# A change to a kernel

A Trainium2 kernel in raw Bass. Each change is traced through the code before it is run; then its result is given, and at the end why.

## The inputs

From the reference program:

~~~python
kernel_name = 'mk_seq_postln_d1_jaxref_r4_aea2b0'
~~~

The reference program's inputs, by name, type and shape:

~~~text
L0_attn_x: float32 [8, 512, 256]
L0_attn_w_down_q: float32 [128, 256]
L0_attn_w_down_kv: float32 [128, 256]
L0_attn_w_up_q: float32 [1024, 128]
L0_attn_w_up_k: float32 [1024, 128]
L0_attn_w_up_v: float32 [1024, 128]
L0_attn_w_out: float32 [256, 1024]
L0_attn_ln_scale: float32 [256]
L0_attn_ln_bias: float32 [256]
L0_ffn_w1_w: float32 [1024, 256]
L0_ffn_w1_s: float32 [1024]
L0_ffn_w2_w: float32 [1024, 256]
L0_ffn_w2_s: float32 [1024]
L0_ffn_h1_w: float32 [1024, 1024]
L0_ffn_h1_s: float32 [1024]
L0_ffn_h2_w: float32 [1024, 1024]
L0_ffn_h2_s: float32 [1024]
L0_ffn_w3_w: float32 [256, 1024]
L0_ffn_w3_s: float32 [256]
~~~

## The kernel

This version passes the check below. Parts that the changes do not touch are left out, as marked.

~~~python
from contextlib import ExitStack
import numpy as np
import concourse.bass as bass
from concourse import mybir
F32 = mybir.dt.float32
F32R = mybir.dt.float32r
I32 = mybir.dt.int32
ACT = mybir.ActivationFunctionType
ALU = mybir.AluOpType
AX = mybir.AxisListType
P = 128
NB, S, D = 8, 512, 256
H, DH = 16, 64
L = 128
F = 1024
TT = S // P
DT = D // P
FT = F // P
NG, GH = 4, 4
HP = H // 2
EPS = 1e-5
RSQRT_MAGIC = 1597463007.0
NEWTON = 3
LN_STEPS = 2 * TT + 2 + 4 * NEWTON + TT
PROLOGUE = ([("hT", 0), ("hT", 1), ("c", 0), ("c", 1)] + [("v", t, 0) for t in range(TT)]
            + [("qk", w, e, g) for g in range(2) for w in range(2) for e in range(2)])
PER_SEQ = {"hT": DT, "c": 2, "v": 2 * TT, "qk": 4 * NG, "rb": HP, "ot": DT, "ob": TT // 2}
def nth(b, key):
    what = key[0]
    at = {"v": lambda t, half: TT * half + t, "qk": lambda w, e, g: 4 * g + 2 * w + e}.get(what, lambda i: i)(*key[1:])
    return PER_SEQ[what] * b + (at + 1)
def qk(w, g):
    return [("qk", w, 0, g), ("qk", w, 1, g)]
SCHED = [
    ([], [("rb", 7)], [("oh", 0, 0), ("oh", 0, 1)]),
    ([("oh", 0, 2)], [("ot", 0)], [("oh", 1, 0), ("oh", 1, 1)]),
    ([("oh", 1, 2), ("ot", 1)], [("rb", 0)], []),
    ([], [("ob", 0)], [("ob", 1)]),
    (qk(0, 2), [("rb", 1)], []),
    (qk(1, 2), [("v", 0, 1)], [("v", 1, 1)]),
    ([("v", 2, 1)], [("rb", 2)], [("v", 3, 1)]),
    (qk(0, 3), [], []),
    (qk(1, 3), [("rb", 3)], [("hT", 0)]),
    ([("hT", 1)], [("c", 0)], [("c", 1)]),
    ([], [("rb", 4)], [("v", 0, 0)]),
    (qk(0, 0), [("v", 1, 0)], []),
    (qk(1, 0), [("rb", 5)], [("v", 2, 0)]),
    ([("v", 3, 0)], [], []),
    (qk(0, 1), [("rb", 6)], []),
    (qk(1, 1), [], []),
]
STEP = {
    "pe": "S0 T0 T1 m0 S1 V0 T2 m1 V1 T3 V2 m2 V3",
    "act": "C H0 H1 m0 E0 H2 m1 H3 E1 m2 R",
    "dve": "W X0 L0 l L1 I m0 l X1 L2 l m1 L3 l m2",
    "pool": "A R",
}
NPLACE = 3
OT = 4
LN_PIECE = 3
LN1_STEP, LN2_STEP = 5, 4
LN1_STEP, LN2_STEP = 1, 4
LN2_STORE, XR_LOAD = 7, 8
OF_PREV = [("rb", 7)] + [("oh", d, i) if i < 3 else ("ot", d) for d in range(2) for i in range(4)] + [("ob", 0), ("ob", 1)]
OF_NEXT = PROLOGUE
LAST_USE = [key for places in SCHED for place in places for key in place][-1]
SLOTS = 2 * GH
QK_READS = 4
WF_AT, WF_COLS = [], 0
for _cols in (DT * F, DT * F, FT * F, FT * F, FT * D):
    WF_AT.append((WF_COLS, _cols))
    WF_COLS += _cols
LO_MASK = 0xFFF
CHECKS = 8
CHUNK = WF_COLS // (NB * CHECKS)
NBK, NWH = 4, 4
BACK = TT // 2
def build(nc, x, w_dn, w_upq, w_upk, w_upv, w_o, ln_sb, rope, wf, s1, s2, sh1, sh2, s3, out):
    x1_dram = nc.dram_tensor("x1_dram", (NB, P, TT * D), F32, kind="Internal").ap()
    ident_sem = nc.alloc_semaphore("ident_built")
    with ExitStack() as keep:
        ident = keep.enter_context(nc.sbuf_tensor("ident", [P, P], F32))
        low_bits = keep.enter_context(nc.sbuf_tensor("low_bits", [P, CHUNK], I32))
        attention(nc, x, w_dn, w_upq, w_upk, w_upv, w_o, ln_sb, rope, x1_dram, ident, ident_sem, wf, low_bits)
        ffn(nc, x1_dram, wf, s1, s2, sh1, sh2, s3, out, ident, low_bits)
def layernorm(nc, dve, rows, dst, stats, mv, ve, y, t, chain, base):
    n = [0]
    wait_for = [0]
    def link(op, *args, last=False):
        if wait_for[0]:
            dve.wait_ge(chain, base + wait_for[0])
            wait_for[0] = 0
        op(*args).then_inc(chain, 1)
        n[0] += 1
        if last:
            wait_for[0] = n[0]
# ... lines 97 to 106 left out
    for _ in range(NEWTON):
# ... lines 108 to 114 left out
def all_of(steps):
    for _ in steps:
        pass
def attention(nc, x, w_dn, w_upq, w_upk, w_upv, w_o, ln_sb, rope, x1_dram, ident, ident_built, wf, low_bits):
    with ExitStack() as ctx:
        def sb(name, shape, dt=F32):
            return ctx.enter_context(nc.sbuf_tensor(name, shape, dt))
        def psum(name, shape):
            return ctx.enter_context(nc.psum_tensor(name, shape, F32))
        def sem(name):
            return ctx.enter_context(nc.semaphore(name))
        wdn = sb("wdn", [P, DT, 2 * L])
        wqk_hi = sb("wqk_hi", [P, 2, H * DH], F32R)
        wqk_lo = sb("wqk_lo", [P, 2, H * DH], F32R)
        wv_hi = sb("wv_hi", [P, H * DH], F32R)
        wv_lo = sb("wv_lo", [P, H * DH], F32R)
        wo = sb("wo", [P, HP, D])
        lnsb = sb("lnsb", [P, 2, DT])
        cs = sb("cs", [P, 2, S])
        xn = sb("xn", [P, TT, D])
        xr = sb("xr", [P, TT, D])
        c_hi = sb("c_hi", [P, 2, S], F32R)
        c_lo = sb("c_lo", [P, 2, S], F32R)
        rq = sb("rq", [P, 2, S])
        rm = sb("rm", [P, 3, S])
        hl = sb("hl", [P, 2, 2, S], F32R)
        q_st = sb("q_st", [P, SLOTS, S], F32R)
        k_st = sb("k_st", [P, SLOTS, 2, S], F32R)
        v_st = sb("v_st", [P, TT, H, 2 * DH], F32R)
        ex = sb("ex", [P, 2, TT, S])
        pt_hi = sb("pt_hi", [P, 2, S], F32R)
        pt_lo = sb("pt_lo", [P, 2, S], F32R)
        ua = sb("ua", [P, S])
        ub = sb("ub", [P, S])
        at = sb("at", [P, HP, S])
        negmax = sb("negmax", [P, 2, TT])
        rsum = sb("rsum", [P, H, TT])
        rinv = sb("rinv", [P, H, TT])
        rinv_b = sb("rinv_b", [P, TT, 2, DH])
        ln_t = [sb(f"ln_{n}", s) for n, s in (("st", [P, TT, 6]), ("mv", [P, TT, 2]), ("ve", [P, TT]),
                                              ("y", [P, TT]), ("t", [P, TT]))]
        hT = sb("hT", [P, DT, S])
        chunk = sb("chunk", [P, CHUNK], I32)
        raw = at
        ps_s = psum("ps_s", [P, TT, S])
        ps_t = psum("ps_t", [P, 2, S])
        ps_v = psum("ps_v", [P, S])
        ps_m = psum("ps_m", [P, S])
        w_loaded = sem("w_loaded")
        up_loaded = [sem(f"up{i}_loaded") for i in range(3)]
        w_hi_done = sem("w_hi_done")
        w_lo_done = sem("w_lo_done")
        xn_loaded = sem("xn_loaded")
        xr_loaded = sem("xr_loaded")
        ln1_chain = sem("ln1_chain")
        ln2_chain = sem("ln2_chain")
        x1_stored = sem("x1_stored")
        ready = {what: sem(f"{what}_ready") for what in PER_SEQ}
        done = {what: sem(f"{what}_done") for what in PER_SEQ}
        c_hi_done = sem("c_hi_done")
        v_hi_done = sem("v_hi_done")
        rope_mul = sem("rope_mul")
        rope_add = sem("rope_add")
        rope_hi = sem("rope_hi")
        rope_lo = sem("rope_lo")
        parked = sem("parked")
        placed = [[sem(f"placed_{n}{s}") for s in range(2)] for n in "qk"]
        s_ready = sem("s_ready")
        max_done = sem("max_done")
        exp_done = sem("exp_done")
        t_ready = sem("t_ready")
        pt_hi_done = sem("pt_hi_done")
        pt_lo_done = sem("pt_lo_done")
        pv_done = sem("pv_done")
        pv_copied = sem("pv_copied")
        u_summed = sem("u_summed")
        rinv_done = sem("rinv_done")
        rinv_b_done = sem("rinv_b_done")
        chunk_loaded = sem("chunk_loaded")
        chunk_seen = sem("chunk_seen")
        park = [[nc.dram_tensor(f"park_{n}{i}", (P, 4 * S), F32, kind="Internal").ap() for i in range(2)] for n in "qk"]
        x_v = x.rearrange("b (t p) d -> b p t d", p=P)
        wf_chunks = wf.rearrange("p (c n) -> c p n", n=CHUNK).bitcast(I32)
        x1_v = x1_dram.rearrange("b p (t d) -> b p t d", t=TT)
        def seqs(eng, body, prologue, epilogue):
            prologue()
            body(0, first=True)
            with eng.Fori(1, NB - 1) as b:
                body(b)
            body(NB - 1, last=True)
            epilogue()
        def keys(h, place, first, last):
            for key in SCHED[h][place]:
                of = -1 if key in OF_PREV else 1 if key in OF_NEXT else 0
                if not (first and of < 0) and not (last and of > 0):
                    yield key, of
        block = ctx.enter_context(nc.Block())
        @block.sync
        def _(sp):
            def moves(b, w, g):
                sp.wait_ge(rope_lo, 2 * NG * b + (2 * g + w + 1))
                spot = park[w][g % 2]
                sp.dma_start(spot, hl[:].rearrange("p e a s -> p (e a s)").bitcast(F32)).then_inc(parked, 16)
                sp.wait_ge(parked, 32 * NG * b + 16 * (2 * g + w + 1))
                s0 = GH * (g % 2)
                blocks = spot.rearrange("(j r) (e a s) -> a e r j s", j=GH, a=2, e=2)
                both = spot.rearrange("(j r) (e z) -> e r j z", j=GH, e=2)
                for half in range(2):
                    for e in range(2):
                        r0 = 64 * half + 32 * e
                        if w == 0:
                            sp.dma_start(q_st[r0:r0 + 32, s0:s0 + GH, :].bitcast(F32),
                                         blocks[half, e]).then_inc(placed[w][g % 2], 16)
                        else:
                            sp.dma_start(k_st[r0:r0 + 32, s0:s0 + GH].rearrange("r j a s -> r j (a s)").bitcast(F32),
                                         both[e]).then_inc(placed[w][g % 2], 16)
            def load_xn(b):
                sp.dma_start(xn[:], x_v[b]).then_inc(xn_loaded, 16)
            def load_xr(b):
                sp.dma_start(xr[:], x_v[b]).then_inc(xr_loaded, 16)
            def prologue():
                sp.dma_start(xn[:], x_v[0]).then_inc(xn_loaded, 16)
                sp.dma_start(lnsb[:], ln_sb).then_inc(w_loaded, 16)
                sp.dma_start(wdn[:], w_dn.rearrange("(k p) n -> p k n", p=P)).then_inc(w_loaded, 16)
                for i, w in enumerate((w_upq, w_upk, w_upv)):
                    sp.dma_start(raw[:, 2 * i:2 * i + 2, :], w.rearrange("p (a s) -> p a s", s=S)).then_inc(up_loaded[i], 16)
                sp.dma_start(cs[:], rope).then_inc(w_loaded, 16)
                sp.dma_start(wo[:], w_o.rearrange("(k p) n -> p k n", p=P)).then_inc(w_loaded, 16)
                load_xr(0)
                sp.wait_ge(done["hT"], DT)
                load_xn(1)
                for g in range(2):
                    for w in range(2):
                        moves(0, w, g)
            def store_x1(b):
                sp.wait_ge(ln2_chain, LN_STEPS * (b + 1))
                sp.dma_start(x1_v[b], xr[:]).then_inc(x1_stored, 16)
            def body(b, first=False, last=False):
                for h in range(H):
                    if h % (H // CHECKS) == 0:
                        i = h // (H // CHECKS)
                        sp.wait_ge(chunk_seen, CHECKS * b + (i + 1))
                        sp.dma_start(chunk[:], wf_chunks[CHECKS * b + i]).then_inc(chunk_loaded, 16)
                    if h == 0 and not last and not first:
                        sp.wait_ge(done["hT"], DT * b + DT)
                        load_xn(b + 1)
                    if h == LN2_STORE and not first:
                        store_x1(b - 1)
                    if h == XR_LOAD and not first:
                        sp.wait_ge(x1_stored, 16 * b)
                        load_xr(b)
                    for place in range(NPLACE):
                        for key, of in keys(h, place, first, last):
                            if key[0] == "qk" and key[2] == 1:
                                moves(b + of, key[1], key[3])
            def epilogue():
                store_x1(NB - 1)
                sp.wait_ge(x1_stored, 16 * NB)
            seqs(sp, body, prologue, epilogue)
        @block.tensor
        def _(pe):
            before = [None]
            def misc(b, key):
                what = key[0]
                if what in ("oh", "ot"):
                    d = key[1]
                    i = OT - 1 if what == "ot" else key[2]
                    if what == "oh" and i == 0:
                        pe.wait_ge(done[before[0][1][0]], nth(*before[0]))
                        pe.wait_ge(done["rb"], HP * b + HP)
                    for p in range(HP // OT * i, HP // OT * (i + 1)):
                        ins = nc.tensor.matmul(ps_m[:], wo[:, p, d * P:(d + 1) * P], at[:, p, :],
# ... lines 287 to 291 left out
                if before[0]:
                    pe.wait_ge(done[before[0][1][0]], nth(*before[0]))
                before[0] = (b, key)
                what = key[0]
# ... lines 296 to 299 left out
                elif what == "c":
                    pe.wait_ge(done["hT"], DT * b + DT)
                    for k in range(DT):
                        ins = nc.tensor.matmul(ps_m[:], wdn[:, k, key[1] * L:(key[1] + 1) * L], hT[:, k, :],
                                               start=k == 0, stop=k == DT - 1)
                elif what == "v":
                    pe.wait_ge(done["c"], 2 * b + 2)
                    t, half = key[1], key[2]
                    lhs = (c_hi, c_hi, c_lo)
# ... lines 309 to 312 left out
                elif what == "qk":
                    pe.wait_ge(done["c"], 2 * b + 2)
                    w, e, g = key[1:]
                    col = (2 * g + e) * P
# ... lines 317 to 327 left out
                elif what == "ob":
                    pe.wait_ge(done["ot"], DT * b + DT)
                    for i in range(2):
                        t = 2 * key[1] + i
# ... lines 332 to 335 left out
            def scores(b, h, pair):
                slot, g = h % SLOTS, h // GH
                if pair == 0 and h % GH == 0:
                    for w in range(2):
                        pe.wait_ge(placed[w][g % 2], 16 * QK_READS * (NG // 2 * b + (g // 2 + 1)))
                if h > 0:
                    pe.wait_ge(exp_done, TT * H * b + TT * (h - 1) + 2 * pair + 2)
# ... lines 343 to 350 left out
            def transposes(b, h, kt):
                n = TT * h + kt
                if kt == 0:
                    pe.wait_ge(exp_done, TT * H * b + TT * (h + 1))
                if n >= 2:
                    pe.wait_ge(pt_lo_done, TT * H * b + n - 1)
                for t in range(TT):
                    ins = nc.tensor.transpose(ps_t[:, kt % 2, t * P:(t + 1) * P], ex[:, h % 2, t, kt * P:(kt + 1) * P], ident[:])
                ins.then_inc(t_ready, 1)
            def values(b, h, kt):
                if kt == 0:
                    pe.wait_ge(pv_copied, H * b + h)
                    if h == 0:
                        pe.wait_ge(done["v"], 2 * TT * b + TT)
                    if h == H // 2:
                        pe.wait_ge(done["v"], 2 * TT * b + 2 * TT)
                pe.wait_ge(pt_lo_done, TT * H * b + TT * h + kt + 1)
                nc.tensor.matmul(ps_v[:], v_st[:, kt, h, :], pt_hi[:, kt % 2, :], start=kt == 0, stop=False)
                nc.tensor.matmul(ps_v[:], v_st[:, kt, h, :], pt_lo[:, kt % 2, :], start=False,
                                 stop=kt == TT - 1).then_inc(pv_done, 1)
            def prologue():
                pe.wait_ge(ident_built, 2)
                pe.wait_ge(w_loaded, 64)
                pe.wait_ge(w_lo_done, 3)
                for key in PROLOGUE:
                    misc(0, key)
                scores(0, 0, 0)
                scores(0, 0, 1)
            def body(b, first=False, last=False):
                if not first:
                    before[0] = (b, LAST_USE)
                def place(h, i):
                    for key, of in keys(h, i, first, last):
                        misc(b + of, key)
                def next_scores(h, pair):
                    if h + 1 < H:
                        scores(b, h + 1, pair)
                    elif not last:
                        scores(b + 1, 0, pair)
                for h in range(H):
                    for tok in STEP["pe"].split():
                        i = int(tok[1])
                        {"S": lambda: next_scores(h, i), "T": lambda: transposes(b, h, i), "m": lambda: place(h, i),
                         "V": lambda: values(b, h, i)}[tok[0]]()
            def epilogue():
                for key in OF_PREV:
                    misc(NB - 1, key)
            seqs(pe, body, prologue, epilogue)
        @block.scalar
        def _(act):
            def exps(b, h, pair):
                act.wait_ge(max_done, 2 * H * b + (2 * h + pair + 1))
                for t in (2 * pair, 2 * pair + 1):
                    nc.scalar.activation(ex[:, h % 2, t, :], ps_s[:, t, :], ACT.Exp, bias=negmax[:, h % 2, t:t + 1],
                                         accum_out=rsum[:, h, t:t + 1]).then_inc(exp_done, 1)
            def pt_his(b, h, kt):
                n = TT * h + kt
                act.wait_ge(t_ready, TT * H * b + (n + 1))
                if n >= 2:
                    act.wait_ge(pv_done, TT * H * b + (n - 1))
                nc.scalar.activation(pt_hi[:, kt % 2, :], ps_t[:, kt % 2, :], ACT.Copy).then_inc(pt_hi_done, 1)
            def copy_pv(b, h):
                act.wait_ge(pv_done, TT * H * b + (TT * h + TT))
                act.wait_ge(done["rb"], HP * b + h // 2)
                r = DH * (h % 2)
                nc.scalar.activation(ua[r:r + DH, :], ps_v[0:DH, :], ACT.Copy)
                nc.scalar.activation(ub[r:r + DH, :], ps_v[DH:2 * DH, :], ACT.Copy).then_inc(pv_copied, 1)
            def rope_his(b, w, g):
                act.wait_ge(rope_add, 2 * NG * b + (2 * g + w + 1))
                act.wait_ge(parked, 32 * NG * b + 16 * (2 * g + w))
                nc.scalar.activation(hl[:, :, 0, :], rm[:, 0:2, :], ACT.Copy).then_inc(rope_hi, 1)
            def misc(b, key):
                what = key[0]
                if what in ("c", "v", "ot", "qk"):
                    act.wait_ge(ready[what], nth(b, key))
                if what == "c":
                    nc.scalar.activation(c_hi[:, key[1], :], ps_m[:], ACT.Copy).then_inc(c_hi_done, 1)
                elif what == "v":
                    t, half = key[1:]
                    nc.scalar.activation(v_st[:, t, half * (H // 2):(half + 1) * (H // 2), 0:DH],
                                         ps_m[:].rearrange("p (h d) -> p h d", d=DH), ACT.Copy).then_inc(v_hi_done, 1)
                elif what == "qk":
                    w, e, g = key[1:]
                    if e == 0:
                        act.wait_ge(rope_add, 2 * NG * b + (2 * g + w))
                    nc.scalar.activation(rq[:, e, :], ps_m[:], ACT.Copy).then_inc(done["qk"], 1)
                elif what == "ot":
                    nc.scalar.activation(hT[:, key[1], :], ps_m[:], ACT.Copy).then_inc(done["ot"], 1)
            def prologue():
                for key in PROLOGUE:
                    misc(0, key)
                    if key[0] == "qk" and key[2] == 1:
                        rope_his(0, key[1], key[3])
                exps(0, 0, 0)
                exps(0, 0, 1)
            def body(b, first=False, last=False):
                def place(h, i):
                    for key, of in keys(h, i, first, last):
                        misc(b + of, key)
                def next_exps(h, pair):
                    if h + 1 < H:
                        exps(b, h + 1, pair)
                    elif not last:
                        exps(b + 1, 0, pair)
                def rope(h):
                    for i in range(NPLACE):
                        for key, of in keys(h, i, first, last):
                            if key[0] == "qk" and key[2] == 1:
                                rope_his(b + of, key[1], key[3])
                def copy_prev(h):
                    if h > 0:
                        copy_pv(b, h - 1)
                    elif not first:
                        copy_pv(b - 1, H - 1)
                for h in range(H):
                    for tok in STEP["act"].split():
                        i = int((tok + "0")[1])
                        {"C": lambda: copy_prev(h), "H": lambda: pt_his(b, h, i), "m": lambda: place(h, i),
                         "E": lambda: next_exps(h, i), "R": lambda: rope(h)}[tok[0]]()
            def epilogue():
                copy_pv(NB - 1, H - 1)
                for key in OF_PREV:
                    misc(NB - 1, key)
            seqs(act, body, prologue, epilogue)
        @block.vector
        def _(dve):
            def maxes(b, h, pair):
                dve.wait_ge(s_ready, 2 * H * b + (2 * h + pair + 1))
                nc.vector.tensor_reduce(negmax[:, h % 2, 2 * pair:2 * pair + 2], ps_s[:, 2 * pair:2 * pair + 2, :],
                                        AX.X, ALU.max, negate=True).then_inc(max_done, 1)
            def pt_los(b, h, kt):
                dve.wait_ge(pt_hi_done, TT * H * b + (TT * h + kt + 1))
                nc.vector.tensor_tensor(pt_lo[:, kt % 2, :], ps_t[:, kt % 2, :], pt_hi[:, kt % 2, :].bitcast(F32),
                                        ALU.subtract).then_inc(pt_lo_done, 1)
            def rinvs(b, p):
                dve.wait_ge(exp_done, TT * H * b + TT * 2 * (p + 1))
                r = rinv[:, 2 * p:2 * p + 2, :]
                nc.vector.reciprocal(r, rsum[:, 2 * p:2 * p + 2, :]).then_inc(rinv_done, 1)
                dve.wait_ge(rinv_done, HP * b + (p + 1))
                nc.vector.tensor_copy(rinv_b[:], r.rearrange("p h t -> p t h").unsqueeze(3).broadcast_to([P, TT, 2, DH])
                                      ).then_inc(rinv_b_done, 1)
            def misc(b, key):
# ... lines 493 to 495 left out
                if what == "hT":
                    d = key[1]
                    nc.vector.tensor_scalar(hT[:, d, :], ps_m[:], lnsb[:, 0, d:d + 1], lnsb[:, 1, d:d + 1],
                                            ALU.mult, ALU.add).then_inc(done["hT"], 1)
                elif what == "c":
                    dve.wait_ge(c_hi_done, 2 * b + (key[1] + 1))
                    nc.vector.tensor_tensor(c_lo[:, key[1], :], ps_m[:], c_hi[:, key[1], :].bitcast(F32),
                                            ALU.subtract).then_inc(done["c"], 1)
                elif what == "v":
                    t, half = key[1:]
                    dve.wait_ge(v_hi_done, nth(b, key))
                    heads = slice_of(half)
                    nc.vector.tensor_tensor(v_st[:, t, heads[0]:heads[1], DH:2 * DH],
                                            ps_m[:].rearrange("p (h d) -> p h d", d=DH),
                                            v_st[:, t, heads[0]:heads[1], 0:DH].bitcast(F32),
                                            ALU.subtract).then_inc(done["v"], 1)
                elif what == "rb":
                    p = key[1]
                    dve.wait_ge(u_summed, HP * b + (p + 1))
                    nc.vector.tensor_tensor(at[:, p, :], ps_m[:], ua[:], ALU.mult).then_inc(done["rb"], 1)
                elif what == "ob":
                    u = key[1]
                    dve.wait_ge(xr_loaded, 16 * b + 16)
                    v = xr[:, 2 * u:2 * u + 2, :].rearrange("p t d -> p (t d)")
                    nc.vector.scalar_tensor_tensor(out=v, in0=v, scalar=2.0, in1=ps_m[:], op0=ALU.mult,
                                                   op1=ALU.add).then_inc(done["ob"], 1)
            def ln1(b):
                dve.wait_ge(xn_loaded, 16 * b + 16)
                return layernorm(nc, dve, xn, xn, *ln_t, ln1_chain, LN_STEPS * b)
            def ln2(b):
                dve.wait_ge(done["ob"], 2 * b + 2)
                return layernorm(nc, dve, xr, xr, *ln_t, ln2_chain, LN_STEPS * b)
            def prologue():
                for i, (hi, lo, scale) in enumerate(((wqk_hi[:, 0], wqk_lo[:, 0], DH ** -0.5),
                                                     (wqk_hi[:, 1], wqk_lo[:, 1], 1.0), (wv_hi[:], wv_lo[:], 1.0))):
                    dve.wait_ge(up_loaded[i], 16)
                    r = raw[:, 2 * i:2 * i + 2, :].rearrange("p a s -> p (a s)")
                    nc.vector.tensor_scalar(hi, r, scale, None, ALU.mult).then_inc(w_hi_done, 1)
                    dve.wait_ge(w_hi_done, i + 1)
                    nc.vector.scalar_tensor_tensor(out=lo, in0=r, scalar=scale, in1=hi.bitcast(F32), op0=ALU.mult,
                                                   op1=ALU.subtract).then_inc(w_lo_done, 1)
                all_of(ln1(0))
                dve.wait_ge(w_loaded, 64)
                for key in PROLOGUE:
                    misc(0, key)
                maxes(0, 0, 0)
                maxes(0, 0, 1)
            def body(b, first=False, last=False):
                def place(h, i):
                    for key, of in keys(h, i, first, last):
                        misc(b + of, key)
                def next_maxes(h, pair):
                    if h + 1 < H:
                        maxes(b, h + 1, pair)
                    elif not last:
                        maxes(b + 1, 0, pair)
                def gather(h):
                    if h % (H // CHECKS) == (H // CHECKS) - 1:
                        n = h // (H // CHECKS)
                        dve.wait_ge(chunk_loaded, 16 * CHECKS * b + 16 * (n + 1))
                        dve.wait_ge(chunk_seen, CHECKS * b + (n + 1))
                        nc.vector.tensor_tensor(low_bits[:], low_bits[:], chunk[:], ALU.bitwise_or).then_inc(chunk_seen, 1)
                norms = [None]
                def piece(h):
                    if norms[0] is None:
                        return
                    for _ in range(LN_PIECE):
                        if next(norms[0], "end") == "end":
                            norms[0] = None
                            return
                for h in range(H):
                    if h == LN2_STEP and not first:
                        if norms[0]:
                            all_of(norms[0])
                        norms[0] = ln2(b - 1)
                    if h == LN1_STEP and not last:
                        if norms[0]:
                            all_of(norms[0])
                        norms[0] = ln1(b + 1)
                    for tok in STEP["dve"].split():
                        i = int((tok + "0")[1])
                        {"W": lambda: gather(h), "X": lambda: next_maxes(h, i), "L": lambda: pt_los(b, h, i),
                         "l": lambda: piece(h), "m": lambda: place(h, i),
                         "I": lambda: rinvs(b, h // 2) if h % 2 == 1 else None}[tok[0]]()
                if norms[0]:
                    all_of(norms[0])
            def epilogue():
                for key in OF_PREV:
                    misc(NB - 1, key)
                all_of(ln2(NB - 1))
            seqs(dve, body, prologue, epilogue)
        @block.gpsimd
        def _(pool):
            def add_parts(b, p):
                pool.wait_ge(pv_copied, H * b + (2 * p + 2))
                nc.gpsimd.tensor_tensor(ua[:], ua[:], ub[:], ALU.add).then_inc(u_summed, 1)
            def rotate(b, w, g):
                pool.wait_ge(done["qk"], nth(b, ("qk", w, 1, g)))
                if not isinstance(b, int) or b + w + g > 0:
                    pool.wait_ge(rope_lo, 2 * NG * b + (2 * g + w))
                cos, sin = cs[:, 0, :], cs[:, 1, :]
                nc.gpsimd.tensor_tensor(rm[:, 0, :], rq[:, 0, :], cos, ALU.mult)
                nc.gpsimd.tensor_tensor(rm[:, 1, :], rq[:, 0, :], sin, ALU.mult).then_inc(rope_mul, 1)
                nc.gpsimd.tensor_tensor(rm[:, 2, :], rq[:, 1, :], sin, ALU.mult)
                pool.wait_ge(rope_mul, 4 * NG * b + 2 * (2 * g + w) + 1)
                nc.gpsimd.tensor_tensor(rq[:, 0, :], rq[:, 1, :], cos, ALU.mult).then_inc(rope_mul, 1)
                pool.wait_ge(rope_mul, 4 * NG * b + 2 * (2 * g + w + 1))
                nc.gpsimd.tensor_tensor(rm[:, 0, :], rm[:, 0, :], rm[:, 2, :], ALU.subtract)
                nc.gpsimd.tensor_tensor(rm[:, 1, :], rm[:, 1, :], rq[:, 0, :], ALU.add).then_inc(rope_add, 1)
                pool.wait_ge(rope_hi, 2 * NG * b + (2 * g + w + 1))
                nc.gpsimd.tensor_tensor(hl[:, :, 1, :], rm[:, 0:2, :], hl[:, :, 0, :].bitcast(F32),
                                        ALU.subtract).then_inc(rope_lo, 1)
            def prologue():
                nc.gpsimd.memset(ident[:], 0.0).then_inc(ident_built, 1)
                pool.wait_ge(ident_built, 1)
                nc.gpsimd.affine_select(out=ident[:], in_=ident[:], compare_op=ALU.not_equal, fill=1.0, base=0,
                                        pattern=[[-1, P]], channel_multiplier=1).then_inc(ident_built, 1)
                nc.gpsimd.memset(low_bits[:], 0).then_inc(chunk_seen, 1)
                pool.wait_ge(w_loaded, 64)
                for g in range(2):
                    for w in range(2):
                        rotate(0, w, g)
            def body(b, first=False, last=False):
                for h in range(H):
                    if h % 2 == 0 and h > 0:
                        add_parts(b, h // 2 - 1)
                    elif h == 0 and not first:
                        add_parts(b - 1, HP - 1)
                    for i in range(NPLACE):
                        for key, of in keys(h, i, first, last):
                            if key[0] == "qk" and key[2] == 1:
                                rotate(b + of, key[1], key[3])
            def epilogue():
                add_parts(NB - 1, HP - 1)
            seqs(pool, body, prologue, epilogue)
def slice_of(half):
    return half * (H // 2), (half + 1) * (H // 2)
def ffn(nc, x1_dram, wf, s1, s2, sh1, sh2, s3, out, ident, low_bits):
    with ExitStack() as ctx:
        def sb(name, shape, dt=F32):
            return ctx.enter_context(nc.sbuf_tensor(name, shape, dt))
        def sem(name):
            return ctx.enter_context(nc.semaphore(name))
        with nc.sbuf_tensor("w_f32", [P, WF_COLS], F32) as w_f32:
            pass
        w_r = sb("w_r", [P, WF_COLS], F32R)
        sc = sb("sc", [P, 4, FT])
        s3_sb = sb("s3_sb", [P, DT])
# ... lines 644 to 654 left out
        bank = ctx.enter_context(nc.psum_tensor("bank", [P, NBK, S], F32))
        bank_y = ctx.enter_context(nc.psum_tensor("bank_y", [P, DT, S], F32))
        bank_x = ctx.enter_context(nc.psum_tensor("bank_x", [P, 2, S], F32))
# ... lines 658 to 682 left out
        def seqs(eng, seq):
            seq(0, 0, 1, first=True)
            with eng.Fori(0, NB // 2 - 1) as i:
                seq(2 * i + 1, 1, i + 2)
                seq(2 * i + 2, 0, i + 2)
            seq(NB - 1, 1, None, last=True)
        @block.sync
        def _(sp):
# ... lines 691 to 694 left out
            for i, (at, cols) in enumerate(WF_AT):
                sp.dma_start(w_f32[:, at:at + cols], wf[:, at:at + cols]).then_inc(w_loaded[i], 16)
            sp.dma_start(xf[1][:], x1_v[1]).then_inc(xf_loaded[1], 16)
            def store(b, u):
                sp.wait_ge(ln_chain, LN_STEPS * b + LN_STEPS)
                sp.dma_start(out_v[b], xf[u][:]).then_inc(stored, 16)
            def seq(b, u, load, first=False, last=False):
                if not first:
                    store(b - 1, 1 - u)
                    if not last:
                        sp.wait_ge(stored, 16 * b)
                        sp.dma_start(xf[1 - u][:], x1_v[b + 1]).then_inc(xf_loaded[1 - u], 16)
            seqs(sp, seq)
            store(NB - 1, 1)
            sp.wait_ge(stored, 16 * NB)
        @block.tensor
        def _(pe):
            def x_in(u, load):
                pe.wait_ge(xf_loaded[u], 16 * load)
                for d in range(DT):
                    for t in range(TT):
                        ins = nc.tensor.transpose(bank_x[:, d, t * P:(t + 1) * P], xf[u][:, t, d * P:(d + 1) * P],
                                                  ident[:])
                    ins.then_inc(x_turned, 1)
            def back(b):
                for v in range(BACK):
                    for t in (2 * v, 2 * v + 1):
                        for d in range(DT):
                            if t == 0:
                                pe.wait_ge(y_copied, DT * b + d + 1)
                            ins = nc.tensor.transpose(bank_x[:, v, (t % 2) * D + d * P:(t % 2) * D + (d + 1) * P],
                                                      yT[:, d, t * P:(t + 1) * P], ident[:])
                    ins.then_inc(y_turned, 1)
            def network(dt):
                def weights(i, m, k, width):
                    at = WF_AT[i][0] + k * width + m * P
                    return (w_r if dt == F32R else w_f32)[:, at:at + P]
                def product(dst, w, x, k, k_tiles):
                    for part in range(2):
                        xp = x[:, k, part, :] if dt == F32R else x[:, k, part, :].bitcast(F32)
                        ins = nc.tensor.matmul(dst, w, xp, start=k + part == 0, stop=k + part == k_tiles)
                    return ins
                def begin(b, n, first):
                    m = n - NBK
                    if m < 0:
                        if not first:
                            pe.wait_ge(gelu_done, 2 * FT * b + (m + 1))
                    elif m < 2 * FT:
                        pe.wait_ge((gate_done, gated)[m % 2], FT * b + (m // 2 + 1))
                    else:
                        pe.wait_ge(gelu_done, 2 * FT * b + (m - 2 * FT + 1))
                    return bank[:, n % NBK, :]
                def seq(b, u, load, first=False, last=False):
                    for m in range(FT):
                        for j in range(2):
# ... lines 750 to 752 left out
                            for k in range(DT):
                                if m == 0 and j == 0:
                                    pe.wait_ge(xT_lo, DT * b + (k + 1))
                                ins = product(dst, weights(j, m, k, F), xT, k, DT)
                            ins.then_inc(filled, 1)
# ... lines 758 to 795 left out
        @block.gpsimd
        def _(pool):
            pool.wait_ge(flag_steps, 4)
            flag = pool.value_load(general[0:1, 0:1], min_val=0, max_val=1)
            with pool.If(flag > 0):
                for i in range(len(WF_AT)):
                    pool.wait_ge(w_rounded[i], 1)
                pool.dma_start(w_f32[:], wf).then_inc(w_again, 16)
        @block.scalar
        def _(act):
            def x_parts(b):
                for d in range(DT):
                    act.wait_ge(x_turned, DT * b + (d + 1))
                    nc.scalar.activation(xT[:, d, 0, :], bank_x[:, d, :], ACT.Copy).then_inc(xT_hi, 1)
            def hi(b, n, dst):
                nc.scalar.activation(dst[:, n % FT, 0, :], whole[:, n % NWH, :], ACT.Copy).then_inc(hi_done, 1)
            def seq(b, u, load, first=False, last=False):
                for m in range(FT + 1):
                    if m < FT:
                        act.wait_ge(filled, 4 * FT * b + (2 * m + 1))
                        if m >= 2:
                            act.wait_ge(gated, FT * b + (m - 1))
                        nc.scalar.activation(gate[:, m % 2, :], bank[:, 2 * m % NBK, :], ACT.Silu,
                                             scale=sc[:, 0, m:m + 1]).then_inc(gate_done, 1)
                    if m > 0:
                        act.wait_ge(gated, FT * b + m)
                        hi(b, m - 1, act_a)
                for j, dst in enumerate((act_b, act_a)):
                    for m in range(FT):
                        n = FT + FT * j + m
                        act.wait_ge(filled, 4 * FT * b + (FT + n + 1))
                        act.wait_ge(lo_done, 3 * FT * b + (n - NWH + 1))
                        nc.scalar.activation(whole[:, n % NWH, :], bank[:, (FT + n) % NBK, :], ACT.Gelu,
                                             scale=sc[:, 2 + j, m:m + 1]).then_inc(gelu_done, 1)
                        act.wait_ge(gelu_done, 2 * FT * b + (n - FT + 1))
                        hi(b, n, dst)
                if not last:
                    x_parts(b + 1)
                for d in range(DT):
                    act.wait_ge(y_ready, DT * b + (d + 1))
                    nc.scalar.activation(yT[:, d, :], bank_y[:, d, :], ACT.Copy,
                                         scale=s3_sb[:, d:d + 1]).then_inc(y_copied, 1)
            act.wait_ge(sc_loaded, 80)
            x_parts(0)
            for i in (2, 4):
                act.wait_ge(w_loaded[i], 16)
                at, cols = WF_AT[i]
                nc.scalar.activation(w_r[:, at:at + cols], w_f32[:, at:at + cols], ACT.Copy).then_inc(w_rounded[i], 1)
            seqs(act, seq)
        @block.vector
        def _(dve):
            def x_parts(b):
                for d in range(DT):
                    dve.wait_ge(xT_hi, DT * b + (d + 1))
                    nc.vector.tensor_tensor(xT[:, d, 1, :], bank_x[:, d, :], xT[:, d, 0, :].bitcast(F32),
                                            ALU.subtract).then_inc(xT_lo, 1)
            def lo(b, n, dst):
                dve.wait_ge(hi_done, 3 * FT * b + (n + 1))
                nc.vector.tensor_tensor(dst[:, n % FT, 1, :], whole[:, n % NWH, :], dst[:, n % FT, 0, :].bitcast(F32),
                                        ALU.subtract).then_inc(lo_done, 1)
            def finish(b, u):
                for v in range(BACK):
                    dve.wait_ge(y_turned, BACK * b + (v + 1))
                    rows = xf[u][:, 2 * v:2 * v + 2, :].rearrange("p t d -> p (t d)")
                    nc.vector.tensor_tensor(rows, rows, bank_x[:, v, :], ALU.add).then_inc(y_added, 1)
                dve.wait_ge(y_added, BACK * b + BACK)
                all_of(layernorm(nc, dve, xf[u], xf[u], *ln_t, ln_chain, LN_STEPS * b))
            def seq(b, u, load, first=False, last=False):
                for m in range(FT + 1):
                    if m < FT:
                        dve.wait_ge(filled, 4 * FT * b + (2 * m + 2))
                        dve.wait_ge(gate_done, FT * b + (m + 1))
                        nc.vector.scalar_tensor_tensor(out=whole[:, m % NWH, :], in0=bank[:, (2 * m + 1) % NBK, :],
                                                       scalar=sc[:, 1, m:m + 1], in1=gate[:, m % 2, :], op0=ALU.mult,
                                                       op1=ALU.mult).then_inc(gated, 1)
                    if m > 0:
                        lo(b, m - 1, act_a)
# ... lines 873 to 876 left out
                if not last:
                    x_parts(b + 1)
            nc.vector.tensor_scalar(low_bits[:], low_bits[:], LO_MASK, None, ALU.bitwise_and).then_inc(flag_steps, 1)
            dve.wait_ge(flag_steps, 1)
            nc.vector.tensor_reduce(low[:], low_bits[:], AX.X, ALU.max).then_inc(flag_steps, 1)
            dve.wait_ge(flag_across, 1)
            nc.vector.tensor_reduce(low[0:1, :], bank_x[0:1, 0, 0:P], AX.X, ALU.max).then_inc(flag_steps, 1)
            dve.wait_ge(flag_steps, 3)
            nc.vector.tensor_scalar(general[:], low[0:1, :], 1.0, None, ALU.min).then_inc(flag_steps, 1)
            dve.wait_ge(sc_loaded, 80)
            x_parts(0)
            for i in (0, 1, 3):
                dve.wait_ge(w_loaded[i], 16)
                at, cols = WF_AT[i]
                nc.vector.tensor_copy(w_r[:, at:at + cols], w_f32[:, at:at + cols]).then_inc(w_rounded[i], 1)
            seqs(dve, seq)
            finish(NB - 1, 1)
def kernel(**inputs):
# ... lines 895 to 898 left out
    A, B = "L0_attn_", "L0_ffn_"
    def even_odd(w):
        return w.reshape(NG, GH, DH // 2, 2, L).transpose(4, 0, 3, 1, 2).reshape(L, H * DH)
# ... lines 902 to 904 left out
    rope = np.stack([np.tile(fn(twice).T, (GH, 1)) for fn in (np.cos, np.sin)], 1).astype(f32)
    def per_partition(v):
        return v.reshape(-1, P).T
    def k_tiles(w):
        return w.reshape(w.shape[0], -1, P).transpose(2, 1, 0).reshape(P, -1)
# ... lines 910 to 916 left out
        "wf": np.concatenate([k_tiles(got[B + n + "_w"]) for n in ("w1", "w2", "h1", "h2", "w3")], 1),
# ... lines 918 to 923 left out
    args = [nc.dram_tensor(k, v.shape, mybir.dt.from_np(v.dtype), kind="ExternalInput").ap() for k, v in arrays.items()]
    out = nc.dram_tensor("out", (NB, S, D), F32, kind="ExternalOutput").ap()
# ... lines 926 to 928 left out
~~~

## The check

Each version is built for the chip and then run in the instruction-level simulator with its race detector on. The run must end, and the outputs must be finite and agree with the reference within bounds. A version can fail by a data race, a semaphore race, a deadlock, NaN or inf, wrong values, a read of memory that it has not written, or a refusal by the build. The simulator fills memory that was never written with NaN and refuses most reads of bytes that still belong to an earlier tile.

## Change 1, to the kernel above

~~~diff
--- before.py
+++ after.py
@@ -23,7 +23,7 @@
 NEWTON = 3
 LN_STEPS = 2 * TT + 2 + 4 * NEWTON + TT
 PROLOGUE = ([("hT", 0), ("hT", 1), ("c", 0), ("c", 1)] + [("v", t, 0) for t in range(TT)]
-            + [("qk", w, e, g) for g in range(2) for w in range(2) for e in range(2)])
+            + [("qk", w, e, g) for g in range(2) for w in range(2) for e in range(2) if (w, g) != (1, 1)])
 PER_SEQ = {"hT": DT, "c": 2, "v": 2 * TT, "qk": 4 * NG, "rb": HP, "ot": DT, "ob": TT // 2}
 def nth(b, key):
     what = key[0]
@@ -32,27 +32,27 @@
 def qk(w, g):
     return [("qk", w, 0, g), ("qk", w, 1, g)]
 SCHED = [
-    ([], [("rb", 7)], [("oh", 0, 0), ("oh", 0, 1)]),
+    (qk(1, 1), [("rb", 7)], [("oh", 0, 0), ("oh", 0, 1)]),
     ([("oh", 0, 2)], [("ot", 0)], [("oh", 1, 0), ("oh", 1, 1)]),
-    ([("oh", 1, 2), ("ot", 1)], [("rb", 0)], []),
-    ([], [("ob", 0)], [("ob", 1)]),
-    (qk(0, 2), [("rb", 1)], []),
-    (qk(1, 2), [("v", 0, 1)], [("v", 1, 1)]),
-    ([("v", 2, 1)], [("rb", 2)], [("v", 3, 1)]),
-    (qk(0, 3), [], []),
-    (qk(1, 3), [("rb", 3)], [("hT", 0)]),
-    ([("hT", 1)], [("c", 0)], [("c", 1)]),
-    ([], [("rb", 4)], [("v", 0, 0)]),
-    (qk(0, 0), [("v", 1, 0)], []),
-    (qk(1, 0), [("rb", 5)], [("v", 2, 0)]),
-    ([("v", 3, 0)], [], []),
+    ([("oh", 1, 2), ("ot", 1)], [("rb", 0)], qk(0, 2)),
+    ([("ob", 0)], [("ob", 1)], []),
+    (qk(1, 2), [("rb", 1)], []),
+    ([("v", 0, 1)], [("v", 1, 1)], [("v", 2, 1)]),
+    (qk(0, 3), [("rb", 2)], [("v", 3, 1)]),
+    ([], [("hT", 0)], [("hT", 1)]),
+    (qk(1, 3), [("rb", 3)], []),
+    ([], [("c", 0)], [("c", 1)]),
+    (qk(0, 0), [("rb", 4)], []),
+    ([("v", 0, 0)], [("v", 1, 0)], []),
+    (qk(1, 0), [("rb", 5)], []),
+    ([("v", 2, 0)], [("v", 3, 0)], []),
     (qk(0, 1), [("rb", 6)], []),
-    (qk(1, 1), [], []),
+    ([], [], []),
 ]
 STEP = {
     "pe": "S0 T0 T1 m0 S1 V0 T2 m1 V1 T3 V2 m2 V3",
-    "act": "C H0 H1 m0 E0 H2 m1 H3 E1 m2 R",
-    "dve": "W X0 L0 l L1 I m0 l X1 L2 l m1 L3 l m2",
+    "act": "C H0 H1 m0 E0 H2 m1 R H3 E1 m2",
+    "dve": "X0 L0 l L1 I m0 l X1 L2 l m1 L3 l m2 W",
     "pool": "A R",
 }
 NPLACE = 3
@@ -71,8 +71,10 @@
     WF_AT.append((WF_COLS, _cols))
     WF_COLS += _cols
 LO_MASK = 0xFFF
-CHECKS = 8
-CHUNK = WF_COLS // (NB * CHECKS)
+CHUNK = 256
+CHECKS = [(8, 10, 4 * CHUNK), (11, 13, 4 * CHUNK), (14, 15, 3 * CHUNK)]
+PER_SEQ_CHUNKS = sum(width for _, _, width in CHECKS) // CHUNK
+assert NB * sum(width for _, _, width in CHECKS) == WF_COLS
 NBK, NWH = 4, 4
 BACK = TT // 2
 def build(nc, x, w_dn, w_upq, w_upk, w_upv, w_o, ln_sb, rope, wf, s1, s2, sh1, sh2, s3, out):
@@ -136,7 +138,7 @@
         c_hi = sb("c_hi", [P, 2, S], F32R)
         c_lo = sb("c_lo", [P, 2, S], F32R)
         rq = sb("rq", [P, 2, S])
-        rm = sb("rm", [P, 3, S])
+        rm = sb("rm", [P, 4, S])
         hl = sb("hl", [P, 2, 2, S], F32R)
         q_st = sb("q_st", [P, SLOTS, S], F32R)
         k_st = sb("k_st", [P, SLOTS, 2, S], F32R)
@@ -154,7 +156,6 @@
         ln_t = [sb(f"ln_{n}", s) for n, s in (("st", [P, TT, 6]), ("mv", [P, TT, 2]), ("ve", [P, TT]),
                                               ("y", [P, TT]), ("t", [P, TT]))]
         hT = sb("hT", [P, DT, S])
-        chunk = sb("chunk", [P, CHUNK], I32)
         raw = at
         ps_s = psum("ps_s", [P, TT, S])
         ps_t = psum("ps_t", [P, 2, S])
@@ -194,7 +195,7 @@
         chunk_seen = sem("chunk_seen")
         park = [[nc.dram_tensor(f"park_{n}{i}", (P, 4 * S), F32, kind="Internal").ap() for i in range(2)] for n in "qk"]
         x_v = x.rearrange("b (t p) d -> b p t d", p=P)
-        wf_chunks = wf.rearrange("p (c n) -> c p n", n=CHUNK).bitcast(I32)
+        wf_v = wf.rearrange("p (b n) -> b p n", b=NB)
         x1_v = x1_dram.rearrange("b p (t d) -> b p t d", t=TT)
         def seqs(eng, body, prologue, epilogue):
             prologue()
@@ -243,20 +244,23 @@
                 load_xr(0)
                 sp.wait_ge(done["hT"], DT)
                 load_xn(1)
-                for g in range(2):
-                    for w in range(2):
-                        moves(0, w, g)
+                for w, g in ((0, 0), (1, 0), (0, 1)):
+                    moves(0, w, g)
             def store_x1(b):
                 sp.wait_ge(ln2_chain, LN_STEPS * (b + 1))
                 sp.dma_start(x1_v[b], xr[:]).then_inc(x1_stored, 16)
             def body(b, first=False, last=False):
                 for h in range(H):
-                    if h % (H // CHECKS) == 0:
-                        i = h // (H // CHECKS)
-                        sp.wait_ge(chunk_seen, CHECKS * b + (i + 1))
-                        sp.dma_start(chunk[:], wf_chunks[CHECKS * b + i]).then_inc(chunk_loaded, 16)
+                    for i, (at, _, width) in enumerate(CHECKS):
+                        if h == at:
+                            if i == 0 and not last:
+                                sp.wait_ge(done["hT"], DT * b + 2 * DT)
+                            else:
+                                sp.wait_ge(chunk_seen, PER_SEQ_CHUNKS * b + (4 * i + 1))
+                            sp.dma_start(xn[:].rearrange("p t d -> p (t d)")[:, 0:width],
+                                         wf_v[b][:, 4 * CHUNK * i:4 * CHUNK * i + width]).then_inc(chunk_loaded, 16)
                     if h == 0 and not last and not first:
-                        sp.wait_ge(done["hT"], DT * b + DT)
+                        sp.wait_ge(chunk_seen, PER_SEQ_CHUNKS * b + 1)
                         load_xn(b + 1)
                     if h == LN2_STORE and not first:
                         store_x1(b - 1)
@@ -432,7 +436,7 @@
                 elif what == "qk":
                     w, e, g = key[1:]
                     if e == 0:
-                        act.wait_ge(rope_add, 2 * NG * b + (2 * g + w))
+                        act.wait_ge(rope_mul, 4 * NG * b + 2 * (2 * g + w))
                     nc.scalar.activation(rq[:, e, :], ps_m[:], ACT.Copy).then_inc(done["qk"], 1)
                 elif what == "ot":
                     nc.scalar.activation(hT[:, key[1], :], ps_m[:], ACT.Copy).then_inc(done["ot"], 1)
@@ -453,8 +457,10 @@
                     elif not last:
                         exps(b + 1, 0, pair)
                 def rope(h):
+                    if h == 0:
+                        return
                     for i in range(NPLACE):
-                        for key, of in keys(h, i, first, last):
+                        for key, of in keys(h - 1, i, first, last):
                             if key[0] == "qk" and key[2] == 1:
                                 rope_his(b + of, key[1], key[3])
                 def copy_prev(h):
@@ -550,11 +556,13 @@
                     elif not last:
                         maxes(b + 1, 0, pair)
                 def gather(h):
-                    if h % (H // CHECKS) == (H // CHECKS) - 1:
-                        n = h // (H // CHECKS)
-                        dve.wait_ge(chunk_loaded, 16 * CHECKS * b + 16 * (n + 1))
-                        dve.wait_ge(chunk_seen, CHECKS * b + (n + 1))
-                        nc.vector.tensor_tensor(low_bits[:], low_bits[:], chunk[:], ALU.bitwise_or).then_inc(chunk_seen, 1)
+                    for i, (_, at, width) in enumerate(CHECKS):
+                        if h == at:
+                            dve.wait_ge(chunk_loaded, 16 * len(CHECKS) * b + 16 * (i + 1))
+                            for n in range(width // CHUNK):
+                                dve.wait_ge(chunk_seen, PER_SEQ_CHUNKS * b + (4 * i + n + 1))
+                                nc.vector.tensor_tensor(low_bits[:], low_bits[:], xn[:, n, :].bitcast(I32),
+                                                        ALU.bitwise_or).then_inc(chunk_seen, 1)
                 norms = [None]
                 def piece(h):
                     if norms[0] is None:
@@ -597,11 +605,11 @@
                 nc.gpsimd.tensor_tensor(rm[:, 0, :], rq[:, 0, :], cos, ALU.mult)
                 nc.gpsimd.tensor_tensor(rm[:, 1, :], rq[:, 0, :], sin, ALU.mult).then_inc(rope_mul, 1)
                 nc.gpsimd.tensor_tensor(rm[:, 2, :], rq[:, 1, :], sin, ALU.mult)
-                pool.wait_ge(rope_mul, 4 * NG * b + 2 * (2 * g + w) + 1)
-                nc.gpsimd.tensor_tensor(rq[:, 0, :], rq[:, 1, :], cos, ALU.mult).then_inc(rope_mul, 1)
+                nc.gpsimd.tensor_tensor(rm[:, 3, :], rq[:, 1, :], cos, ALU.mult).then_inc(rope_mul, 1)
                 pool.wait_ge(rope_mul, 4 * NG * b + 2 * (2 * g + w + 1))
                 nc.gpsimd.tensor_tensor(rm[:, 0, :], rm[:, 0, :], rm[:, 2, :], ALU.subtract)
-                nc.gpsimd.tensor_tensor(rm[:, 1, :], rm[:, 1, :], rq[:, 0, :], ALU.add).then_inc(rope_add, 1)
+                nc.gpsimd.tensor_tensor(rm[:, 1, :], rm[:, 1, :], rm[:, 3, :], ALU.add).then_inc(rope_add, 1)
+            def rope_los(b, w, g):
                 pool.wait_ge(rope_hi, 2 * NG * b + (2 * g + w + 1))
                 nc.gpsimd.tensor_tensor(hl[:, :, 1, :], rm[:, 0:2, :], hl[:, :, 0, :].bitcast(F32),
                                         ALU.subtract).then_inc(rope_lo, 1)
@@ -612,9 +620,9 @@
                                         pattern=[[-1, P]], channel_multiplier=1).then_inc(ident_built, 1)
                 nc.gpsimd.memset(low_bits[:], 0).then_inc(chunk_seen, 1)
                 pool.wait_ge(w_loaded, 64)
-                for g in range(2):
-                    for w in range(2):
-                        rotate(0, w, g)
+                for w, g in ((0, 0), (1, 0), (0, 1)):
+                    rotate(0, w, g)
+                    rope_los(0, w, g)
             def body(b, first=False, last=False):
                 for h in range(H):
                     if h % 2 == 0 and h > 0:
@@ -625,6 +633,10 @@
                         for key, of in keys(h, i, first, last):
                             if key[0] == "qk" and key[2] == 1:
                                 rotate(b + of, key[1], key[3])
+                    for i in range(NPLACE if h else 0):
+                        for key, of in keys(h - 1, i, first, last):
+                            if key[0] == "qk" and key[2] == 1:
+                                rope_los(b + of, key[1], key[3])
             def epilogue():
                 add_parts(NB - 1, HP - 1)
             seqs(pool, body, prologue, epilogue)
~~~

### Trace

1. Hunks in order.
- PROLOGUE drops ("qk",1,e,1); OF_NEXT is the same list.
- SCHED moves the ps_m jobs; qk(1,1) now sits at h=0, and h=15 is empty.
- STEP: ACT's R moves before H3; DVE's W moves to the end.
- CHECKS becomes three (load, gather, width) entries, CHUNK 256.
- rm grows to 4 planes; tile chunk goes; the check data lands in xn.
- SP: three prologue moves, new waits on done["hT"] and chunk_seen.
- ACT: the rq guard changes from rope_add to rope_mul; rope_his runs one step later.
- DVE: gather loops over 256-column pieces of xn.
- Pool: rm[:, 3] replaces the rq overwrite; rope_los is split off and runs one step later.

2. Space. The attention tiles per partition: wdn 2048, wqk pair 16384, wv pair 8192, wo 8192, lnsb 16, cs 4096, xn and xr 8192, c pair 8192, rq 4096, rm 8192, hl 8192, q_st 16384, k_st 32768, v_st 32768, ex 16384, pt pair 8192, ua and ub 4096, at 16384, negmax, rsum and rinv 544, rinv_b 2048, ln tiles 176, hT 4096, ident 512, low_bits 1024. The sum is 211168 bytes against about 208 KiB, which the Trainium skill's SBUF page gives as usable. The net change is +2048 - 1408 - 384 = +256. It fits.

3. Check arithmetic. WF_COLS = 2048+2048+8192+8192+2048 = 22528. Widths 1024+1024+768 = 2816, times 8 = 22528, so the assert holds. PER_SEQ_CHUNKS = 11.

4. Does the xn reuse overwrite live rows? In body 0 at h=8, SP waits `done["hT"], DT * b + 2 * DT` = 4, meaning both hT jobs of sequence 1, now at h=7. Those evacuations follow PE's reads of xn and so ln1's writes. The load at h=11 waits chunk_seen >= 5, that is the memset plus four ORs; at h=14 it waits >= 9. load_xn(2) in body 1 waits 12 = 1 + 11. Gather waits 48b + 16(i+1) on chunk_loaded. The last body, b=7, waits 78, all ORs of bodies 0 to 6. These places are ordered.

5. Does delaying rope_los deadlock Pool? rotate waits rope_lo for all earlier pairs, and rope_los of step h-1 is issued after the rotate of step h. qk pairs sit at h = 0, 2, 4, 6, 8, 10, 12, 14, so their rope_los fall on odd steps with no rotate. ACT's rope uses `keys(h - 1, ...)` likewise, and the skipped h=15 keys are empty. For qk(1,1) in body 0, b+w+g = 2, and the wait is rope_lo >= 3, exactly the three prologue pairs.

6. Is rq free when ACT refills it? `act.wait_ge(rope_mul, 4 * NG * b + 2 * (2 * g + w))` counts two increments per earlier rotate; the second sits on the rm[:, 3] multiply, the last reader of rq. The rm[:, 2] multiply precedes it on Pool's strict FIFO queue, each core working on its own partitions in order. The rm sums no longer read rq. The subtract and add wait for both increments. Ordered.

7. Are q_st slots replaced too early? qk(0,3) is at h=6 m0, while PE's scores(b,7,1) come at S1 of that step, later. The move needs rope_hi, which ACT issues at R of step 7, behind E1 of step 6; that exp waits on max_done, which waits on s_ready of scores(7,1). h=10 and h=14 close the same way. qk(0,2) at h=2 m2 follows S1 on PE itself.

8. Other uses of the schedule order: c(next) at h=9 comes after qk(1,3) at h=8 and v half 1 at h=5-6; rb0 at h=2 m1 comes after ("ot",1) at m0; ln2 at step 4 comes after ob 1 at h=3. No conflict. The PE bodies of hT, rb and the matmul tails are left out; the shared wait before them is printed.

9. What else derives from SCHED? `LAST_USE = [key for places in SCHED for place in places for key in place][-1]`. Before the change, the last entry was ("qk",1,1,1), at h=15. Now h=15 is `([], [], [])` and h=14 is `(qk(0,1), [("rb", 6)], [])`, so LAST_USE = ("rb", 6).

10. How is it used? In PE's body: `if not first: before[0] = (b, LAST_USE)`. The old key was in OF_NEXT, so its job, run in body b-1, belonged to sequence b, and nth(b, ...) was its right count. ("rb", 6) is in neither OF_PREV nor OF_NEXT: it runs with of = 0, so the one in body b-1 belongs to sequence b-1. The pair (b, ("rb", 6)) names a job of the present body instead.

11. Numbers at b=1. The first misc on PE is ("qk",1,0,1) at h=0 m0, which is neither oh nor ot. It reaches `pe.wait_ge(done[before[0][1][0]], nth(*before[0]))`: done["rb"] >= 8*1 + 7 = 15. In body 0, rb 7 is skipped since first holds and its of is -1; rb 0 to 6 give 7 increments. Only DVE's `misc` for "rb" increments done["rb"].

12. Can the other eight arrive without PE? The next would be rb 7 of sequence 0 at h=0 place 1, after PE's blocked m0 in PE's program order. DVE at that step also runs L2 and L3, whose T2 and T3 transposes follow m0 on PE. rb 0 to 6 of sequence 1 come at h=2 to 14, later still. PE holds at value 7 waiting for 15, and no other engine can raise it. Body 0 escapes because there `before` still holds the prologue's last key, ("qk",0,1,1) of sequence 0, with the true count.

13. Weighing. The prologue and body 0 show no race in the printed lines. The first trip of the loop, b=1, stops for ever at PE's first ps_m job on every schedule. The semaphores, counts and order involved are all printed. The forecast is a hang, ahead of any output comparison.

Verdict before the run: it deadlocks (chance of passing: 3 in 100).

### Result

The version deadlocked.

~~~text
DeadlockException: Deadlock detected!
simulate(): machine quiescent with 6 timeline(s) still parked — deadlock:
  Core 0: PE waits for DVE, DVE waits for PE.
  The program has branches, so an instruction said to be still to come may never run.
  Core 0: PE is stuck at I-12653 (FusedRegOps, just before kernel.py:324): rb_done (Sem123) is 7 and must be >= 15. DVE I-5503 (TensorTensor, kernel.py:521) would add 1, but comes 5 instructions after I-5490, where DVE is stuck; 16 more instructions would add to it.
  Core 0: DVE is stuck at I-5490 (TensorReduce, kernel.py:485): s_ready (Sem137) is 35 and must be >= 36. PE I-1344 (Matmult, kernel.py:352) adds 1 on each pass of its loop, and PE is stuck in that loop at I-12653; 61 more instructions would add to it.
  Core 0: SP is stuck at I-168 (DMACopy, kernel.py:218): rope_lo (Sem131) is 11 and must be >= 12. PL I-6788 (TensorTensor, kernel.py:614) would add 1, but comes 8 instructions after I-12690, where PL is stuck; 12 more instructions would add to it.
  Core 0: ACT is stuck at I-3913 (RegisterAlu, just before kernel.py:440): qk_ready (Sem115) is 22 and must be >= 23. PE I-1368 (Matmult, kernel.py:324) would add 1, but comes 3 instructions after I-12653, where PE is stuck; 25 more instructions would add to it.
  Core 0: PL is stuck at I-12690 (FusedRegOps, just before kernel.py:605): qk_done (Sem122) is 22 and must be >= 24. ACT I-3915 (Activation, kernel.py:440) would add 1, but comes 1 instruction after I-3913, where ACT is stuck; 25 more instructions would add to it.
~~~

## Trying a fix

Steps 9 to 12 found it: PE's rb_done is 7 and must be >= 15, the pair (b, LAST_USE) naming ("rb", 6) of the wrong sequence. DVE, SP, ACT and PL are parked behind PE. The repair must count that job for b - 1.

~~~diff
--- before.py
+++ after.py
@@ -383,5 +383,5 @@
             def body(b, first=False, last=False):
                 if not first:
-                    before[0] = (b, LAST_USE)
+                    before[0] = (b - 1, LAST_USE)
                 def place(h, i):
                     for key, of in keys(h, i, first, last):
~~~

At the start of body b the wait becomes rb_done >= 8 * (b - 1) + 7, which is 7 at b=1, exactly the last job that used ps_m. It still guards the bank, and rb 7 comes later. Loop trips already pass b - 1 to misc, so the expression is of a known form. The counts of xn, rope and the parked keys agree over the loop trips; a race hidden behind the hang or in left-out lines is the remaining risk. Chance of passing: 90 in 100.

The patched version passed the check.

The run confirms that the loop now gets past its first `ps_m` job and that the printed check finds no further fault; the patched version was not run on a chip. The patch cures the fault and gives up no overlap and no part of the change. Its `b - 1` holds only while the last job is one of the present sequence. Deriving the offset from `OF_NEXT`, beside `LAST_USE`, would keep it right when the table ends on a key of the next sequence.

## Why change 1 failed

The key seeded at a loop head must carry the sequence of the job that the previous body ran last. The rule comes from `keys`, which gives `OF_PREV` keys the offset -1, `OF_NEXT` keys 1 and all other keys 0. Before the change the table ended on a key run ahead, so plain `b` was its true sequence. A chip would hang too: the program itself emits a wait whose missing increments all depend on PE work that comes after it.

The trace in hindsight. The forecast was right, and by the real cause. Steps 9 to 12 decided it. Recounted: 211168 bytes, 22528 columns, chunk_seen 5, 9, 12 and 78, and nth 15 all hold. The message shows that DVE parks at X1, before the L2 and L3 that step 12 names; both lie behind the same PE job, so the cycle stands.

Step 8 left the unprinted PE bodies open. The patched version settles the xn reuse, the split rope and the rq guard only for the simulator's check. The trace named no second fault.

To carry over. When a schedule table is reordered, recompute every value derived from its position, such as a "last job" key seeded at a loop head. Check that the key's sequence offset still matches the count it waits for at the first loop trip.
